# Storing the second attention layer's score columns and destination scores from the middle node stage, and the store count that its end waits for

A Trainium2 kernel in raw Bass, reviewed for correctness before it was run.

## The reference

~~~python
import numpy as np
import jax
import jax.numpy as jnp
def _softmax(x, axis=-1):
    return jax.nn.softmax(x, axis=axis)
def _gelu(x):
    return jax.nn.gelu(x, approximate=True)
def _silu(x):
    return jax.nn.silu(x)
def _sigmoid(x):
    return jax.nn.sigmoid(x)
def _layernorm(x, axis=-1, eps=1e-05):
    m = jnp.mean(x, axis=axis, keepdims=True)
    v = jnp.var(x, axis=axis, keepdims=True)
    return (x - m) / jnp.sqrt(v + eps)
def _scatter_add(tgt, idx, src, axis=0):
    return tgt.at[idx].add(src)
def _segment_sum(src, seg, n):
    return jax.ops.segment_sum(src, seg, n)
kernel_name = 'mk_gnn_preln_d4_gnn_r32_2cb539'
def setup_inputs(seed: int=0):
    np.random.seed(seed)
    _w = jnp.asarray
    def _rec_inputs():
        import jax
        import jax.numpy as jnp
        _gk = jax.random.key(seed)
        x = -0.0003713 + 1 * jax.random.normal(jax.random.fold_in(_gk, 1), (3125, 128), jnp.float32)
        src = jax.random.randint(jax.random.fold_in(_gk, 2), (50000,), 0, 3125, jnp.int32)
        dst = jax.random.randint(jax.random.fold_in(_gk, 3), (50000,), 0, 3125, jnp.int32)
        _o = jnp.argsort(dst, stable=True)
        src = src[_o]
        dst = dst[_o]
        edge_weight = jax.random.uniform(jax.random.fold_in(_gk, 13), (50000,), jnp.float32, 0.0, 1)
        return (x, src, dst, edge_weight)
    x, src, dst, edge_weight = _rec_inputs()
    def _L0_gnn_setup():
        import jax, jax.numpy as jnp
        import numpy as np
        N_NODES = 3125
        N_EDGES = 50000
        DIM_IN = 128
        DIM_OUT = 128
        key = jax.random.key(seed)
        k1, k2, k3, k4, k5, k6 = jax.random.split(key, 6)
        stdv = 1.0 / np.sqrt(DIM_OUT)
        inputs = {'input': jax.random.normal(k1, (N_NODES, DIM_IN), dtype=jnp.float32), 'edge_src': jax.random.randint(k2, (N_EDGES,), 0, N_NODES, dtype=jnp.int32), 'edge_dst': jax.random.randint(k3, (N_EDGES,), 0, N_NODES, dtype=jnp.int32), 'edge_weight': jax.random.uniform(k4, (N_EDGES,), dtype=jnp.float32), 'weight': jax.random.uniform(k5, (DIM_IN, DIM_OUT), dtype=jnp.float32, minval=-stdv, maxval=stdv), 'bias': jax.random.uniform(k6, (DIM_OUT,), dtype=jnp.float32, minval=-stdv, maxval=stdv)}
        return inputs
    _L0_gnn_all = _L0_gnn_setup()
    _L0_gnn_in = {k: v for k, v in _L0_gnn_all.items() if k in ('weight', 'bias')}
    del _L0_gnn_all
    def _L1_gnn_setup():
        import jax, jax.numpy as jnp
        import numpy as np
        N = 3125
        E = 25000
        D = 128
        OUT = 128
        key = jax.random.key(seed)
        k = jax.random.split(key, 6)
        x = jax.random.normal(k[0], (N, D), dtype=jnp.float32)
        edge_index = jax.random.randint(k[1], (2, E), 0, N, dtype=jnp.int64)
        Wl = jax.random.normal(k[2], (D, OUT), dtype=jnp.float32) / np.sqrt(D)
        bl = jax.random.normal(k[3], (OUT,), dtype=jnp.float32) * 0.01
        Wr = jax.random.normal(k[4], (D, OUT), dtype=jnp.float32) / np.sqrt(D)
        br = jax.random.normal(k[5], (OUT,), dtype=jnp.float32) * 0.01
        return {'x': x, 'edge_index': edge_index, 'Wl': Wl, 'bl': bl, 'Wr': Wr, 'br': br}
    _L1_gnn_all = _L1_gnn_setup()
    _L1_gnn_in = {k: v for k, v in _L1_gnn_all.items() if k in ('Wl', 'bl', 'Wr', 'br')}
    del _L1_gnn_all
    def _L2_gnn_setup():
        import jax, jax.numpy as jnp
        import numpy as np
        N, E, D, H, LAYERS = (50000, 25000, 128, 8, 2)
        LRELU_ALPHA = 0.2
        def _seg_softmax(logits, seg, n):
            m = jax.ops.segment_max(logits, seg, num_segments=n)
            z = jnp.exp(logits - m[seg])
            s = jax.ops.segment_sum(z, seg, num_segments=n)
            return z / jnp.maximum(s[seg], 1e-16)
        def _gat_layer(x, src, dst, W, a_src, a_dst, concat):
            n = x.shape[0]
            outs = []
            for h in range(W.shape[0]):
                Wh = x @ W[h]
                es = Wh @ a_src[h]
                ed = Wh @ a_dst[h]
                e = jax.nn.leaky_relu(es[src] + ed[dst], LRELU_ALPHA)
                att = _seg_softmax(e, dst, n)
                out = jax.ops.segment_sum(att[:, None] * Wh[src], dst, num_segments=n)
                outs.append(out)
            if concat:
                return jax.nn.elu(jnp.concatenate(outs, axis=-1))
            return jnp.mean(jnp.stack(outs, axis=0), axis=0)
        def _rel_gcn_layer(x, src, dst, w, W):
            n = x.shape[0]
            deg = jax.ops.segment_sum(w, dst, num_segments=n)
            norm = w / jnp.maximum(deg[dst], 1e-16)
            h = x @ W
            agg = jax.ops.segment_sum(norm[:, None] * h[src], dst, num_segments=n)
            return jax.nn.relu(agg)
        key = jax.random.key(seed)
        ks = jax.random.split(key, 12)
        s = 1.0 / np.sqrt(D)
        return {'x': jax.random.normal(ks[0], (N, D), dtype=jnp.float32), 'edge_index': jax.random.randint(ks[1], (2, E), 0, N, dtype=jnp.int64), 'edge_weight': jax.random.uniform(ks[2], (E,), dtype=jnp.float32), 'gat_W0': jax.random.normal(ks[3], (H, D, D // H), dtype=jnp.float32) * s, 'gat_a0_src': jax.random.normal(ks[4], (H, D // H), dtype=jnp.float32) * s, 'gat_a0_dst': jax.random.normal(ks[5], (H, D // H), dtype=jnp.float32) * s, 'gat_W1': jax.random.normal(ks[6], (H, D, D), dtype=jnp.float32) * s, 'gat_a1_src': jax.random.normal(ks[7], (H, D), dtype=jnp.float32) * s, 'gat_a1_dst': jax.random.normal(ks[8], (H, D), dtype=jnp.float32) * s, 'gcn_W0': jax.random.normal(ks[9], (D, D), dtype=jnp.float32) * s, 'gcn_W1': jax.random.normal(ks[10], (D, D), dtype=jnp.float32) * s}
    _L2_gnn_all = _L2_gnn_setup()
    _L2_gnn_in = {k: v for k, v in _L2_gnn_all.items() if k in ('gat_W0', 'gat_a0_src', 'gat_a0_dst', 'gat_W1', 'gat_a1_src', 'gat_a1_dst', 'gcn_W0', 'gcn_W1')}
    del _L2_gnn_all
    def _L3_gnn_setup():
        import jax, jax.numpy as jnp
        import numpy as np
        STEP = 10
        def _diffusion(x, edge_index, t):
            N = x.shape[0]
            self_loop = jnp.arange(N, dtype=edge_index.dtype)
            row = jnp.concatenate([edge_index[0], self_loop])
            col = jnp.concatenate([edge_index[1], self_loop])
            deg = jax.ops.segment_sum(jnp.ones_like(col, x.dtype), col, num_segments=N)
            dinv = deg ** (-0.5)
            norm = dinv[row] * dinv[col]
            t_norm = jax.nn.softmax(t, axis=0)
            def step(h, _):
                h = jax.ops.segment_sum(norm[:, None] * h[row], col, num_segments=N)
                return (h, h)
            _, hs = jax.lax.scan(step, x, None, length=STEP - 1)
            return t_norm[0] * x + jnp.einsum('kf,knf->nf', t_norm[1:], hs)
        key = jax.random.key(seed)
        k1, k2, k3, k4, k5 = jax.random.split(key, 5)
        N, E, F_in, F_out, K = (50000, 18750, 128, 128, 1)
        x = jax.random.normal(k1, (N, F_in), dtype=jnp.float32)
        edge_index = jax.random.randint(k2, (2, E), 0, N, dtype=jnp.int64)
        t = jax.random.normal(k3, (STEP, F_in), dtype=jnp.float32) * 0.1
        glorot = lambda k, shape: jax.random.uniform(k, shape, jnp.float32, -1.0, 1.0) * jnp.sqrt(6.0 / (shape[-2] + shape[-1]))
        init_weight = glorot(k4, (K, F_in, F_out))
        root_weight = glorot(k5, (1, K, F_in, F_out))
        bias = jnp.zeros((1, K, 1, F_out), dtype=jnp.float32)
        return {'x': x, 'edge_index': edge_index, 't': t, 'init_weight': init_weight, 'root_weight': root_weight, 'bias': bias}
    _L3_gnn_all = _L3_gnn_setup()
    _L3_gnn_in = {k: v for k, v in _L3_gnn_all.items() if k in ('t', 'init_weight', 'root_weight', 'bias')}
    del _L3_gnn_all
    return {'x': x, 'src': src, 'dst': dst, 'edge_weight': edge_weight, 'L0_gnn_weight': _L0_gnn_in['weight'], 'L0_gnn_bias': _L0_gnn_in['bias'], 'L1_gnn_Wl': _L1_gnn_in['Wl'], 'L1_gnn_bl': _L1_gnn_in['bl'], 'L1_gnn_Wr': _L1_gnn_in['Wr'], 'L1_gnn_br': _L1_gnn_in['br'], 'L2_gnn_gat_W0': _L2_gnn_in['gat_W0'], 'L2_gnn_gat_a0_src': _L2_gnn_in['gat_a0_src'], 'L2_gnn_gat_a0_dst': _L2_gnn_in['gat_a0_dst'], 'L2_gnn_gat_W1': _L2_gnn_in['gat_W1'], 'L2_gnn_gat_a1_src': _L2_gnn_in['gat_a1_src'], 'L2_gnn_gat_a1_dst': _L2_gnn_in['gat_a1_dst'], 'L2_gnn_gcn_W0': _L2_gnn_in['gcn_W0'], 'L2_gnn_gcn_W1': _L2_gnn_in['gcn_W1'], 'L3_gnn_t': _L3_gnn_in['t'], 'L3_gnn_init_weight': _L3_gnn_in['init_weight'], 'L3_gnn_root_weight': _L3_gnn_in['root_weight'], 'L3_gnn_bias': _L3_gnn_in['bias']}
def reference(x, src, dst, edge_weight, L0_gnn_weight, L0_gnn_bias, L1_gnn_Wl, L1_gnn_bl, L1_gnn_Wr, L1_gnn_br, L2_gnn_gat_W0, L2_gnn_gat_a0_src, L2_gnn_gat_a0_dst, L2_gnn_gat_W1, L2_gnn_gat_a1_src, L2_gnn_gat_a1_dst, L2_gnn_gcn_W0, L2_gnn_gcn_W1, L3_gnn_t, L3_gnn_init_weight, L3_gnn_root_weight, L3_gnn_bias):
    import jax
    import jax.numpy as jnp
    def _L0_gnn_ref(input, edge_src, edge_dst, edge_weight, weight, bias):
        import jax, jax.numpy as jnp
        import numpy as np
        N_NODES = 3125
        N_EDGES = 50000
        DIM_IN = 128
        DIM_OUT = 128
        support = jnp.matmul(input, weight)
        gathered = support[edge_src] * edge_weight[:, None]
        output = jax.ops.segment_sum(gathered, edge_dst, num_segments=input.shape[0])
        return output + bias
    def _L1_gnn_ref(x, edge_index, Wl, bl, Wr, br):
        import jax, jax.numpy as jnp
        import numpy as np
        N = 3125
        E = 25000
        D = 128
        OUT = 128
        n = x.shape[0]
        tgt = edge_index[0]
        nbr = edge_index[1]
        agg_sum = jax.ops.segment_sum(x[nbr], tgt, num_segments=n)
        deg = jax.ops.segment_sum(jnp.ones((edge_index.shape[1],), x.dtype), tgt, num_segments=n)
        agg = agg_sum / jnp.maximum(deg, 1.0)[:, None]
        out = jax.nn.relu(x @ Wl + bl + agg @ Wr + br)
        norm = jnp.linalg.norm(out, axis=1, keepdims=True) + 1e-06
        return out / norm
    def _L2_gnn_ref(x, edge_index, edge_weight, gat_W0, gat_a0_src, gat_a0_dst, gat_W1, gat_a1_src, gat_a1_dst, gcn_W0, gcn_W1):
        import jax, jax.numpy as jnp
        import numpy as np
        N, E, D, H, LAYERS = (50000, 25000, 128, 8, 2)
        LRELU_ALPHA = 0.2
        def _seg_softmax(logits, seg, n):
            m = jax.ops.segment_max(logits, seg, num_segments=n)
            z = jnp.exp(logits - m[seg])
            s = jax.ops.segment_sum(z, seg, num_segments=n)
            return z / jnp.maximum(s[seg], 1e-16)
        def _gat_layer(x, src, dst, W, a_src, a_dst, concat):
            n = x.shape[0]
            outs = []
            for h in range(W.shape[0]):
                Wh = x @ W[h]
                es = Wh @ a_src[h]
                ed = Wh @ a_dst[h]
                e = jax.nn.leaky_relu(es[src] + ed[dst], LRELU_ALPHA)
                att = _seg_softmax(e, dst, n)
                out = jax.ops.segment_sum(att[:, None] * Wh[src], dst, num_segments=n)
                outs.append(out)
            if concat:
                return jax.nn.elu(jnp.concatenate(outs, axis=-1))
            return jnp.mean(jnp.stack(outs, axis=0), axis=0)
        def _rel_gcn_layer(x, src, dst, w, W):
            n = x.shape[0]
            deg = jax.ops.segment_sum(w, dst, num_segments=n)
            norm = w / jnp.maximum(deg[dst], 1e-16)
            h = x @ W
            agg = jax.ops.segment_sum(norm[:, None] * h[src], dst, num_segments=n)
            return jax.nn.relu(agg)
        src, dst = (edge_index[0], edge_index[1])
        gat_params = [(gat_W0, gat_a0_src, gat_a0_dst), (gat_W1, gat_a1_src, gat_a1_dst)]
        gcn_params = [gcn_W0, gcn_W1]
        x1, x2 = (x, x)
        for i in range(LAYERS):
            W, a_s, a_d = gat_params[i]
            x1 = _gat_layer(x1, src, dst, W, a_s, a_d, concat=i != LAYERS - 1)
            x2 = _rel_gcn_layer(x2, src, dst, edge_weight, gcn_params[i])
        return jnp.maximum(x1, x2)
    def _L3_gnn_ref(x, edge_index, t, init_weight, root_weight, bias):
        import jax, jax.numpy as jnp
        import numpy as np
        STEP = 10
        def _diffusion(x, edge_index, t):
            N = x.shape[0]
            self_loop = jnp.arange(N, dtype=edge_index.dtype)
            row = jnp.concatenate([edge_index[0], self_loop])
            col = jnp.concatenate([edge_index[1], self_loop])
            deg = jax.ops.segment_sum(jnp.ones_like(col, x.dtype), col, num_segments=N)
            dinv = deg ** (-0.5)
            norm = dinv[row] * dinv[col]
            t_norm = jax.nn.softmax(t, axis=0)
            def step(h, _):
                h = jax.ops.segment_sum(norm[:, None] * h[row], col, num_segments=N)
                return (h, h)
            _, hs = jax.lax.scan(step, x, None, length=STEP - 1)
            return t_norm[0] * x + jnp.einsum('kf,knf->nf', t_norm[1:], hs)
        y = _diffusion(x, edge_index, t)
        out = jnp.einsum('nf,kfg->kng', y, init_weight)
        out = out + jnp.einsum('nf,kfg->kng', y, root_weight[0])
        out = out + bias[0]
        out = jax.nn.relu(out)
        return out.mean(axis=0)
    edge_index = jnp.stack([src, dst])
    h = jnp.maximum(_layernorm(x, axis=-1), 0.0)
    x = x + _L0_gnn_ref(h, src, dst, edge_weight, L0_gnn_weight, L0_gnn_bias)
    h = jnp.maximum(_layernorm(x, axis=-1), 0.0)
    x = x + _L1_gnn_ref(h, edge_index, L1_gnn_Wl, L1_gnn_bl, L1_gnn_Wr, L1_gnn_br)
    h = jnp.maximum(_layernorm(x, axis=-1), 0.0)
    x = x + _L2_gnn_ref(h, edge_index, edge_weight, L2_gnn_gat_W0, L2_gnn_gat_a0_src, L2_gnn_gat_a0_dst, L2_gnn_gat_W1, L2_gnn_gat_a1_src, L2_gnn_gat_a1_dst, L2_gnn_gcn_W0, L2_gnn_gcn_W1)
    h = jnp.maximum(_layernorm(x, axis=-1), 0.0)
    x = x + _L3_gnn_ref(h, edge_index, L3_gnn_t, L3_gnn_init_weight, L3_gnn_root_weight, L3_gnn_bias)
    return x
_drawn_inputs = setup_inputs
def setup_inputs(seed=0):
    import zlib
    import numpy as np
    out = dict(_drawn_inputs(seed))
    spreads = {'L3_gnn_bias': (0.0, 0.317)}
    factors = {'L0_gnn_bias': 2.738,
     'L1_gnn_bl': 200.0,
     'L1_gnn_br': 200.0,
     'L2_gnn_gat_a0_src': 198.825,
     'L2_gnn_gat_a0_dst': 200.0,
     'L2_gnn_gat_a1_src': 200.0,
     'L2_gnn_gat_a1_dst': 200.0,
     'L3_gnn_t': 43.495,
     'L1_gnn_Wr': 2.679,
     'L1_gnn_Wl': 4.204}
    for name, (base, spread) in spreads.items():
        noise = np.random.default_rng([zlib.crc32(name.encode()), seed]).standard_normal(out[name].shape)
        drawn = base * np.exp(spread * noise) if base else spread * noise
        out[name] = jnp.asarray(drawn.astype(out[name].dtype))
    for name, factor in factors.items():
        out[name] = (out[name] * factor).astype(out[name].dtype)
    return out
~~~

## The kernel before

This version passed the check below.

Parts that the change does not touch are left out, as marked.

~~~python
from contextlib import ExitStack
import concourse.bass as bass
from concourse import mybir
F32, BF16 = mybir.dt.float32, mybir.dt.bfloat16
F32R = mybir.dt.float32r
I32, U32, I16 = mybir.dt.int32, mybir.dt.uint32, mybir.dt.int16
ALU = mybir.AluOpType
ACT = mybir.ActivationFunctionType
AX_X = mybir.AxisListType.X
AX_XY = mybir.AxisListType.XY
P = 128
D = 128
N = 3125
NB = -(-N // P)
NP = NB * P
E = 50000
NC = 392
WIN = 16
H = 8
BC = 8
NBATCH = NC // BC
BIG = 1e30
STEPS = 10
GUARD = 5000
WORDS = 53200
CW = NB * NP // 2
SMALL, LARGE = 2.0 ** -110, 2.0 ** 110
# ... lines 28 to 88 left out
def build(nc, a, out):
    ctx = ExitStack()
    with ctx:
        sem = lambda name: ctx.enter_context(nc.semaphore(name))
        arena_at = -(-nc.sbuf_base // 32) * 32
        arena = ctx.enter_context(nc.sbuf_tensor("arena", [P, WORDS], F32))
        banks = ctx.enter_context(nc.psum_tensor("banks", [P, 8, 512], F32))
# ... lines 96 to 112 left out
        def dram(name, shape, dt=F32):
            return nc.dram_tensor(name, shape, dt).ap()
# ... lines 115 to 117 left out
        gat0_table = dram("gat0_table", [NP, D + H])
        gat1_table = dram("gat1_table", [NP, 2 * D + H])
        value_table = dram("value_table", [NP, 2 * D + H])
        ed_table = [dram(f"ed_table{i}", [NP, H]) for i in range(2)]
        adj_rows = dram("adj_rows", [P, CW])
        turned_rows = dram("turned_rows", [P, NP])
# ... lines 124 to 138 left out
        SRC = keep.get([NC], I32)
        REL = keep.get([NC])
        WT = keep.get([NC])
        FI = keep.get([NC], I32)
        SHARED = keep.get([NC])
        FLAG = keep.get([1], I32)
        keep_end = keep.word
        C = at(0, [NB, NP], BF16)
        CF = at(0, [CW])
        ACC0 = at(keep_end, [NP])
        AGG = at(keep_end, [NP])
        odeg = at(keep_end + NP + NB * 3 * D // 2, [NB])
        ACC = at(0, [H + 1, NP])
        ACC2 = at(0, [2, NP])
        SACC = at(keep_end, [NP], parts=3 * (H + 1))
        ring_at = (H + 1) * NP
        X1, X2 = at(ring_at, [NB, D]), at(ring_at + NP, [NB, D])
        node_at = keep_end + NP
        gat = [{k: a[f"L2_gnn_{v}"] for k, v in (("W", f"gat_W{i}"), ("src", f"gat_a{i}_src"), ("dst", f"gat_a{i}_dst"))}
# ... lines 158 to 170 left out
        ln_var, ln_std = Signal(sem("ln_var")), Signal(sem("ln_std"))
        tables_stored = Signal(sem("tables_stored"))
        node_signals = [node_tail, node_weights, node_x, *node_rows, node_turned, node_copied, node_product, node_added, node_made, *node_stored,
                        ln_var, ln_std, tables_stored]
        NG = len(groups())
        def gather(e, into, table, index):
# ... lines 177 to 188 left out
        T = NC // P + 1
# ... lines 190 to 232 left out
        def setup():
# ... lines 234 to 239 left out
            FB = s0.get([NC])
# ... lines 241 to 409 left out
        CUTS = [0, 5, 10, 15, 20, NB]
        PIECES_SAVED = 16 * (len(CUTS) - 1)
        ADJ = PIECES_SAVED + 16
        loops_made, l1_counted = sem("loops_made"), sem("l1_counted")
        loops_at = 51200
        NLOW = 12
        QUAD = 4
# ... lines 417 to 425 left out
        TURN = 27
        NCOUNTED = NB - 2
# ... lines 428 to 441 left out
        NODES = [Node(b) for b in range(NB)]
        FIRST_LATE = next(b for b in range(NB) if NODES[b].slot + 32 > NC)
        QUARTERS = [(b, q) for b in range(FIRST_LATE) for q in range(NLOW // QUAD)]
        def layer0_edges(early):
            s2 = Space(at, L0_at)
            R, RX, RBANK = L0_RING, 4, 4
            W1 = WIN + 1
            CC = NB * W1
            CS = W1 + CC
            G = s2.get([R, D])
            BY_HI_D = s2.get([RX, CC + 3], BF16)
            BY_LO = s2.get([RX, P], BF16)
            SH = s2.get([4, NB + 1])
            S = s2.get([2, BC, W1])
            columns = s2.get([CC + 1], I16)
            LO, KEY = s2.get([NC]), s2.get([NC])
            STEP = s2.get([NC], I32)
# ... lines 459 to 462 left out
            LOI, HII, HI = temp.get([NC], I32), temp.get([NC], I32), temp.get([NC])
            CT = [at(CT_at + k * QUAD * P // 2, [QUAD * P], BF16) for k in range(2)]
            windows_in = lambda c: banks[:, c % RBANK, 0:CS].rearrange("p (b w) -> p b w", w=W1)
            OUT = banks[:, 7, 0:D]
# ... lines 467 to 474 left out
            LAST = max(NC + 3, max(n.slot for n in NODES) + 17)
# ... lines 476 to 765 left out
        def layer1_sums(begin, early):
            early.weights = node_weights.use(early.landed)
            AHEAD = 6
            ONE = NB - 1
# ... lines 770 to 778 left out
            CT = [at(CT_at, [QUAD * P], BF16), at(CT_at + QUAD * P // 2, [QUAD * P], BF16), at(CT3_at, [QUAD * P], BF16)]
# ... lines 780 to 880 left out
        def layer1_nodes(begin):
            X = at(keep_end + NP, [NB, D])
# ... lines 883 to 984 left out
        def layer1_tables(begin, early):
            ROW = 2 * D + 2 * H
            GR = groups()
# ... lines 988 to 999 left out
            turned, copied = node_turned.use(NG), node_copied.use(NG)
            stored, tabled = node_stored[0].use(16 * NG), tables_stored.use(32 * NG)
            ln_in, ln_out = ln_var.use(NG), ln_std.use(NG)
            def landed(e):
# ... lines 1004 to 1007 left out
            def sp(e):
# ... lines 1009 to 1013 left out
                for g, (b0, n) in enumerate(GR):
# ... lines 1015 to 1017 left out
                    e.dma_start(blocks(value_table)[:, b0:b0 + n, :], T0[:, b0:b0 + n, 0:2 * D + H]).then_inc(tabled.sem, 16)
                    e.dma_start(blocks(ed_table[0])[:, b0:b0 + n, :], T0[:, b0:b0 + n, 2 * D + H:]).then_inc(tabled.sem, 16)
            def pe(e):
                def turn_rows(g):
# ... lines 1022 to 1202 left out
        def scores(i, turn, Hn, V, ES, space, begin):
            K = D // H if i == 0 else D
# ... lines 1205 to 1239 left out
            def dve(e):
# ... lines 1241 to 1252 left out
                for g, (b0, n) in enumerate(groups()):
                    k = g % 2
                    e.wait_ge(product.sem, product.at(g + 1))
                    e.tensor_copy(ES[:, b0:b0 + n, :], banks[:, 4 + k, 0:n * 2 * H].rearrange("p (b s) -> p b s", s=2 * H)).then_inc(added.sem, 1)
            return Stage(sp=sp, act=act, dve=dve, pe=pe, done=done)
        def layer2_tables0(begin):
            H2 = at(keep_end, [NB, D])
            space = Space(at, keep_end + NP)
            V, ES = space.get([2 * H]), space.get([NB, 2 * H])
            inner = scores(0, 0, H2, V, ES, space, begin)
            stored = tables_stored.use(48)
            def sp(e):
                inner.sp(e)
                inner.done(e)
                e.dma_start(blocks(gat0_table)[:, :, 0:D], H2).then_inc(stored.sem, 16)
                e.dma_start(blocks(gat0_table)[:, :, D:D + H], ES[:, :, 0:H]).then_inc(stored.sem, 16)
                e.dma_start(blocks(ed_table[0]), ES[:, :, H:2 * H]).then_inc(stored.sem, 16)
            def done(e):
                e.wait_ge(stored.sem, stored.at(48))
# ... lines 1272 to 1281 left out
        SLOTS, AFTER, LEAD, PER = 10, 11, 2, 3
        def layer2_edges(i, begin, nodes):
            table, row = value_table if i == 0 else gat1_table, 2 * D + H
            acc, GROUPS = (ACC2, 2) if i == 0 else (ACC, H + 1)
            space = Space(at, node_at)
            RB = 5
            RING = RB * BC
            G = at(ring_at, [RING, row])
            R4, R3, RS, RE, RO = 4, 3, 7, 3, 5
            OH = [space.get([BC, WIN + 1], BF16) for _ in range(RO)]
            OHW = [space.get([BC * WIN], BF16) for _ in range(2)]
            OT = [space.get([P]) for _ in range(2)]
            EDR = [space.get([H]) for _ in range(RE)]
            BD = [space.get([BC, H]) for _ in range(2)]
            DLI = [space.get([P + 2], I32, 64) for _ in range(2)]
            DLF = [space.get([P + 2], parts=64) for _ in range(2)]
            EQ = [space.get([P + 1], parts=64) for _ in range(2)]
            MF, MN = ([space.get([P], parts=64) for _ in range(R3)] for _ in range(2))
            Z = [space.get([64]) for _ in range(2)]
            ZT = [space.get([P], parts=64) for _ in range(R3)]
            FW = space.get([P], parts=64)
            ML = [space.get([P], parts=64) for _ in range(R4)]
            MM = space.get([P], parts=64)
            DF = [space.get([P], parts=64) for _ in range(2)]
            A = [space.get([BC, H + 1]) for _ in range(R3)]
            if i:
                S = [space.get([H + 1, WIN + 1]) for _ in range(RS)]
            else:
                OHF, OHV = ([space.get([BC, WIN + 1]) for _ in range(R3)] for _ in range(2))
            AP = [space.get([BC, 3, H + 1], BF16) for _ in range(R3)]
            RST = space.get([BC, H + 1])
            SH = [space.get([GROUPS]) for _ in range(2)]
            SHW = [space.get([1], parts=3 * (H + 1)) for _ in range(2)]
            assert space.word <= end_weights_at
            HS = PER * WIN + 1
            PS = GROUPS * HS
            NGR = -(-NC // PER)
            last_of = lambda g: min(PER * g + PER, NC) - 1
            NBK = 4 if i else 5
# ... lines 1321 to 1340 left out
            def sp(e):
                begin(e)
                first = Windows(e, FI, f"e2w_{i}")
                for b in range(NBATCH):
# ... lines 1345 to 1353 left out
                    for j in range(BC):
                        e.dma_start(EDR[b % RE][j * WIN:(j + 1) * WIN, :], first.rows(ed_table[i], b * BC + j)).then_inc(of_windows[b % RE], 16)
                    ap = bass.AP(tensor=dst_flat.tensor, offset=b * BC * P, ap=[[P, BC], [0, H], [1, P + 2]])
                    if b >= 2:
# ... lines 1358 to 1621 left out
                    k3 = b % R3
                    e.wait_ge(e2_a, nb0 + b + 1)
                    e.wait_ge(e2_less, nb0 + b + 1)
                    if i == 0:
                        e.activation(OHF[k3], OH[b % RO], ACT.Copy)
                    e.activation(AP[k3][:, :, 0, :], A[k3], ACT.Copy).then_inc(e2_hi, 1)
                def keep_shared(g):
                    c = last_of(g)
                    e.wait_ge(e2_mm, nc0 + c + 1)
                    if g >= 2:
                        e.wait_ge(e2_shared, sh0 + g - 1)
                    e.activation(SH[g % 2], sums_in(c)[:, :, WIN], ACT.Copy)
                    e.activation(SHW[g % 2], weights_in(c)[:, WIN:WIN + 1], ACT.Copy).then_inc(e2_kept, 1)
                def store(c):
                    if c % BC == 0:
                        first.load(c)
                    if c % PER == 0 and c:
                        e.wait_ge(e2_shared, sh0 + c // PER)
                    if c:
                        e.wait_ge(e2_acc, nc0 + c)
                    else:
                        e.wait_ge(e2_zero, i + 1)
                    e.activation(first.of(acc, c), sums_in(c)[:, :, 0:WIN], ACT.Copy).then_inc(e2_acc, 1)
                    if c:
                        e.wait_ge(e2_sacc, nc0 + c)
                    e.activation(first.of(SACC, c), weights_in(c)[:, 0:WIN], ACT.Copy).then_inc(e2_sacc, 1)
                for p in range(NBATCH + 4):
                    for q in range(SLOTS):
                        c = sums_at.get(SLOTS * p + q)
                        if c is not None:
                            if c % PER == 0 and c:
                                keep_shared(c // PER - 1)
                            if c >= 7:
                                store(c - 7)
                        if q == 0 and p < NBATCH:
                            windows_alone(p)
                        if q == 2 and p < NBATCH:
                            turned(p)
                        if i:
                            nodes.act_at(e, p, q)
                        if q == 6 and 2 <= p < NBATCH + 2:
                            expo(p - 2)
                        if q == 9 and p < NBATCH:
                            logits_turned(p)
                        if q == 9 and 2 <= p < NBATCH + 2:
                            turned_back(p - 2)
                            high_part(p - 2)
                whole = PER * (NGR - 1)
                for c in range(NC - 7, whole):
                    store(c)
                keep_shared(NGR - 1)
                for c in range(whole, NC):
                    store(c)
                first.free()
            return Stage(sp=sp, act=act, pool=pool, dve=dve, pe=pe)
        def l2_edges0_done(e):
            e.wait_ge(e2_sacc, NC)
        def l2_edges1_done(e):
            e.wait_ge(e2_sacc, 2 * NC)
        ws_turned = sem("ws_turned")
        m0_low, m0_exp = sem("m0_low"), sem("m0_exp")
        def weight_sums_pe(e, rows):
            for b in range(NB):
                x = e.matmul(banks[:, 0, b * (H + 1):(b + 1) * (H + 1)], SACC[0:rows, b * P:(b + 1) * P], add_parts[0:rows, :], start=True, stop=True)
            x.then_inc(ws_turned, 1)
        def weight_sums_dve(e, i, SV):
            e.wait_ge(ws_turned, i + 1)
            dve_own.do(e.tensor_scalar_max(SV, banks[:, 0, 0:NB * (H + 1)].rearrange("p (b h) -> p b h", h=H + 1), 1e-16))
            dve_own.settle(e)
            dve_own.do(e.reciprocal(SV, SV))
        def layer2_nodes0(begin, rows, turn=0):
            K = D // H
            space = Space(at, node_at)
            SV = space.get([NB, H + 1])
            Wg, Wc = space.get([H, K]), space.get([D])
            EX = space.get([NB, D])
            V = at(node_at, [2 * H])
            ES = at(node_at + 2 * H, [NB, 2 * H])
            weights, product, added, made = node_weights.use(32), node_product.use(NG), node_added.use(NG), node_made.use(1)
            def sp(e):
                begin(e)
                e.dma_start(Wg, gat[0]["W"].rearrange("h f k -> f h k")).then_inc(weights.sem, 16)
                e.dma_start(Wc, a["L2_gnn_gcn_W0"]).then_inc(weights.sem, 16)
            def pe(e):
                begin(e)
                weight_sums_pe(e, rows)
                e.wait_ge(weights.sem, weights.at(32))
                for g, (b0, n) in enumerate(groups()):
                    k = g % 2
                    if g >= 2:
                        e.wait_ge(added.sem, added.at(g - 1))
                    for q in range(n):
                        b = b0 + q
                        for h in range(H):
                            e.matmul(banks[:, 2 + k, q * D + h * K:q * D + (h + 1) * K], ACC[:, h, b * P:(b + 1) * P], Wg[:, h, :], start=True, stop=True)
                        x = e.matmul(banks[:, 4 + k, q * D:(q + 1) * D], ACC[:, H, b * P:(b + 1) * P], Wc, start=True, stop=True)
                    x.then_inc(product.sem, 1)
            def dve(e):
                do, settle = dve_own.do, lambda: dve_own.settle(e)
                begin(e)
                weight_sums_dve(e, 0, SV)
                settle()
                for g, (b0, n) in enumerate(groups()):
                    k = g % 2
                    e.wait_ge(product.sem, product.at(g + 1))
                    e.tensor_tensor(X1[:, b0:b0 + n, :].rearrange("p b (h k) -> p b h k", h=H),
                                    banks[:, 2 + k, 0:n * D].rearrange("p (b h k) -> p b h k", h=H, k=K),
                                    SV[:, b0:b0 + n, 0:H].unsqueeze(3).broadcast_to([P, n, H, K]), ALU.mult)
                    e.tensor_tensor(X2[:, b0:b0 + n, :], banks[:, 4 + k, 0:n * D].rearrange("p (b f) -> p b f", f=D),
                                    SV[:, b0:b0 + n, H:H + 1].broadcast_to([P, n, D]), ALU.mult).then_inc(added.sem, 1)
                e.wait_ge(added.sem, added.at(NG))
                e.tensor_scalar_min(EX, X1, 0.0).then_inc(m0_low, 1)
                do(e.tensor_scalar_max(X2, X2, 0.0))
                e.wait_ge(m0_exp, 1)
                do(e.tensor_scalar_add(EX, EX, -1.0))
                settle()
                e.scalar_tensor_tensor(X1, X1, 0.0, EX, ALU.max, ALU.add).then_inc(made.sem, 1)
            def act(e):
                e.wait_ge(m0_low, 1)
                e.activation(EX, EX, ACT.Exp).then_inc(m0_exp, 1)
            def x1_made(e):
                e.wait_ge(made.sem, made.at(1))
            stored = tables_stored.use(64)
            def done(e):
                e.wait_ge(stored.sem, stored.at(64))
            inner = scores(1, turn, X1, V, ES, Space(at, node_at + 2 * H * (NB + 1)), x1_made)
            def sp_all(e):
                sp(e)
                inner.sp(e)
                inner.done(e)
                e.dma_start(blocks(gat1_table)[:, :, 0:D], X1).then_inc(stored.sem, 16)
                e.dma_start(blocks(gat1_table)[:, :, D:D + H], ES[:, :, 0:H]).then_inc(stored.sem, 16)
                e.dma_start(blocks(gat1_table)[:, :, D + H:], X2).then_inc(stored.sem, 16)
                e.dma_start(blocks(ed_table[1]), ES[:, :, H:2 * H]).then_inc(stored.sem, 16)
            def pe_all(e):
                pe(e)
                inner.pe(e)
            def act_all(e):
                act(e)
                inner.act(e)
            def dve_all(e):
                dve(e)
                inner.dve(e)
            return Stage(sp=sp_all, act=act_all, dve=dve_all, pe=pe_all, done=done)
        def layer2_mid(begin):
            space = Space(at, 2 * NP, ring_at)
            W = space.get([H, D])
            AV, PR = space.get([2, H * D]), space.get([2, H * D])
            V, ES, SV = space.get([2 * H]), space.get([NB, 2 * H]), space.get([NB, H + 1])
            EX = [space.get([4, D]) for _ in range(2)]
            HT = [space.get([4 * D]) for _ in range(2)]
            K = D // H
            spans = groups()
            product, turned, scored = node_product.use(NG), node_turned.use(NG), node_tail.use(NG)
            copied, added, made = node_copied.use(NG), node_added.use(NG), node_made.use(NG)
            stored = tables_stored.use(16 * (2 * NG + 2))
            def done(e):
                e.wait_ge(stored.sem, stored.at(16 * (2 * NG + 2)))
            def scores_out(e):
                e.wait_ge(added.sem, added.at(NG))
            def sp(e):
                e.wait_ge(adj_saved, ADJ)
                e.dma_start(W, gat[1]["W"].rearrange("h f k -> f h k")).then_inc(sc_w, 16)
                for j, k in enumerate(("src", "dst")):
                    e.dma_start(AV[:, j, :], gat[1][k].rearrange("h k -> (h k)").partition_broadcast(P)).then_inc(sc_a, 16)
                begin(e)
                for g, (b0, n) in enumerate(spans):
                    e.wait_ge(m0_exp, g + 1)
                    e.dma_start(blocks(gat1_table)[:, b0:b0 + n, D + H:], X2[:, b0:b0 + n, :]).then_inc(stored.sem, 16)
                    e.wait_ge(made.sem, made.at(g + 1))
                    e.dma_start(blocks(gat1_table)[:, b0:b0 + n, 0:D], X1[:, b0:b0 + n, :]).then_inc(stored.sem, 16)
                scores_out(e)
                e.dma_start(blocks(gat1_table)[:, :, D:D + H], ES[:, :, 0:H]).then_inc(stored.sem, 16)
                e.dma_start(blocks(ed_table[1]), ES[:, :, H:2 * H]).then_inc(stored.sem, 16)
            def pe(e):
                begin(e)
                weight_sums_pe(e, 3 * (H + 1))
                def rows(g):
                    b0, n = spans[g]
                    k = g % 2
                    if g >= 2:
                        e.wait_ge(m0_low, g - 1)
                        e.wait_ge(m0_exp, g - 1)
                    for q in range(n):
                        b = b0 + q
                        e.transpose(banks[:, 2 + k, q * D:(q + 1) * D], ACC2[:, 0, b * P:(b + 1) * P], ident)
                        x = e.transpose(banks[:, 4 + k, q * D:(q + 1) * D], ACC2[:, 1, b * P:(b + 1) * P], ident)
                    x.then_inc(product.sem, 1)
                def turn(g):
                    b0, n = spans[g]
                    e.wait_ge(made.sem, made.at(g + 1))
                    if g >= 2:
                        e.wait_ge(copied.sem, copied.at(g - 1))
                    for q in range(n):
                        x = e.transpose(banks[:, 6 + g % 2, q * P:(q + 1) * P], X1[:, b0 + q, :], ident)
                    x.then_inc(turned.sem, 1)
                def score(g):
                    b0, n = spans[g]
                    k = g % 2
                    e.wait_ge(copied.sem, copied.at(g + 1))
                    e.wait_ge(sc_vec, 1)
                    e.wait_ge(m0_low, 1)
                    if g >= 2:
                        e.wait_ge(added.sem, added.at(g - 1))
                    for q in range(n):
                        x = e.matmul(banks[:, k, q * 2 * H:(q + 1) * 2 * H], HT[k][:, q * P:(q + 1) * P], V, start=True, stop=True)
                    x.then_inc(scored.sem, 1)
                for g in range(NG + 3):
                    if g < NG:
                        rows(g)
                    if 2 <= g < NG + 2:
                        turn(g - 2)
                    if g >= 3:
                        score(g - 3)
            def act(e):
                e.wait_ge(sc_scaled, 1)
                def rectified(g):
                    b0, n = spans[g]
                    e.wait_ge(product.sem, product.at(g + 1))
                    for q in range(n):
                        e.activation(X2[:, b0 + q, :], banks[:, 4 + g % 2, q * D:(q + 1) * D], ACT.Relu, scale=SV[:, b0 + q, H:H + 1])
                def expo(g):
                    b0, n = spans[g]
                    e.wait_ge(m0_low, g + 1)
                    ex = EX[g % 2][:, 0:n, :]
                    e.activation(ex, ex, ACT.Exp).then_inc(m0_exp, 1)
                def copy(g):
                    b0, n = spans[g]
                    k = g % 2
                    e.wait_ge(turned.sem, turned.at(g + 1))
                    if g >= 2:
                        e.wait_ge(scored.sem, scored.at(g - 1))
                    e.activation(HT[k][:, 0:n * P], banks[:, 6 + k, 0:n * P], ACT.Copy).then_inc(copied.sem, 1)
                for g in range(NG + 2):
                    if g < NG:
                        rectified(g)
                        expo(g)
                    if g >= 2:
                        copy(g - 2)
            def dve(e):
                do, settle = dve_own.do, lambda: dve_own.settle(e)
                e.wait_ge(sc_w, 16)
                e.wait_ge(sc_a, 32)
                do(e.tensor_tensor(PR, W.rearrange("p h k -> p (h k)").unsqueeze(1).broadcast_to([P, 2, H * D]), AV, ALU.mult))
                settle()
                e.tensor_reduce(V, PR.rearrange("p a (h k) -> p (a h) k", k=D), AX_X, ALU.add).then_inc(sc_vec, 1)
                begin(e)
                e.wait_ge(ws_turned, 1)
                do(e.tensor_scalar_max(SV, banks[:, 0, 0:NB * (H + 1)].rearrange("p (b h) -> p b h", h=H + 1), 1e-16))
                settle()
                e.reciprocal(SV, SV).then_inc(sc_scaled, 1)
                e.wait_ge(sc_scaled, 1)
                def scale(g):
                    b0, n = spans[g]
                    ex = EX[g % 2][:, 0:n, :]
                    e.wait_ge(product.sem, product.at(g + 1))
                    do(e.tensor_tensor(X1[:, b0:b0 + n, :].rearrange("p b (h k) -> p b h k", h=H),
                                       banks[:, 2 + g % 2, 0:n * D].rearrange("p (b h k) -> p b h k", h=H, k=K),
                                       SV[:, b0:b0 + n, 0:H].unsqueeze(3).broadcast_to([P, n, H, K]), ALU.mult))
                    if g >= 2:
                        e.wait_ge(made.sem, made.at(g - 1))
                    settle()
                    e.tensor_scalar_min(ex, X1[:, b0:b0 + n, :], 0.0).then_inc(m0_low, 1)
                def finish(g):
                    b0, n = spans[g]
                    ex, x1 = EX[g % 2][:, 0:n, :], X1[:, b0:b0 + n, :]
                    e.wait_ge(m0_exp, g + 1)
                    do(e.tensor_scalar_add(ex, ex, -1.0))
                    settle()
                    e.scalar_tensor_tensor(x1, x1, 0.0, ex, ALU.max, ALU.add).then_inc(made.sem, 1)
                def keep(g):
                    b0, n = spans[g]
                    e.wait_ge(scored.sem, scored.at(g + 1))
                    e.tensor_copy(ES[:, b0:b0 + n, :], banks[:, g % 2, 0:n * 2 * H].rearrange("p (b s) -> p b s", s=2 * H)).then_inc(added.sem, 1)
                for g in range(NG + 3):
                    if g < NG:
                        scale(g)
                    if 1 <= g < NG + 1:
                        finish(g - 1)
                    if g >= 3:
                        keep(g - 3)
            return Stage(sp=sp, act=act, dve=dve, pe=pe, done=done), scores_out
        m1_summed = sem("m1_summed")
        adj_back = [sem("adj_back0"), sem("adj_back1")]
        def layer2_nodes1(begin, rows):
            space = Space(at, node_at)
            SV = space.get([NB, H + 1])
            Wg, Wc = space.get([H, D]), space.get([D])
            PR = [space.get([H, D]) for _ in range(2)]
            C2 = space.get([NB, D])
            ln_at = node_at + NB * (H + 1)
            weights, x_in, product, added = node_weights.use(32), node_x.use(16), node_product.use(NB), node_added.use(NB)
            made, stored = node_made.use(1), node_stored[0].use(32)
            ln = layer_norm_of()
            def done(e):
                e.wait_ge(stored.sem, stored.at(32))
            def sp(e):
                begin(e)
                e.dma_start(Wg, gat[1]["W"].rearrange("h f k -> f h k")).then_inc(weights.sem, 16)
                e.dma_start(Wc, a["L2_gnn_gcn_W1"]).then_inc(weights.sem, 16)
                e.dma_start(X1, blocks(x_rows)).then_inc(x_in.sem, 16)
                e.wait_ge(made.sem, made.at(1))
                e.dma_start(blocks(x_rows), X1).then_inc(stored.sem, 16)
                e.dma_start(blocks(h_rows), X2).then_inc(stored.sem, 16)
            def pe(e):
                begin(e)
                weight_sums_pe(e, rows)
                e.wait_ge(weights.sem, weights.at(32))
                for b in range(NB):
                    k = b % 2
                    if b >= 2:
                        e.wait_ge(added.sem, added.at(b - 1))
                    for h in range(H):
                        e.matmul(banks[:, 2 + 2 * k + h // 4, (h % 4) * D:(h % 4 + 1) * D], ACC[:, h, b * P:(b + 1) * P], Wg[:, h, :], start=True, stop=True)
                    e.matmul(banks[:, 6 + k, 0:D], ACC[:, H, b * P:(b + 1) * P], Wc, start=True, stop=True).then_inc(product.sem, 1)
            def act(e):
                layer_norm_act(e, ln, Space(at, ln_at))
            def dve(e):
                do, settle = dve_own.do, lambda: dve_own.settle(e)
                begin(e)
                weight_sums_dve(e, 1, SV)
                settle()
                do(e.tensor_scalar_mul(SV[:, :, 0:H], SV[:, :, 0:H], 1.0 / H))
                settle()
                for b in range(NB):
                    k = b % 2
                    e.wait_ge(product.sem, product.at(b + 1))
                    if b >= 2:
                        e.wait_ge(m1_summed, b - 1)
# ... lines 1951 to 1953 left out
                    settle()
                    e.tensor_reduce(X2[:, b, :], PR[k].rearrange("p h f -> p f h"), AX_X, ALU.add).then_inc(m1_summed, 1)
                e.wait_ge(m1_summed, NB)
                do(e.tensor_tensor(X2, X2, C2, ALU.max))
                e.wait_ge(x_in.sem, x_in.at(16))
                settle()
                do(e.tensor_tensor(X1, X1, X2, ALU.add))
                settle()
                layer_norm_dve(e, ln, X1, X2, Space(at, ln_at)).then_inc(made.sem, 1)
            return Stage(sp=sp, act=act, dve=dve, pe=pe, done=done)
        t_loaded, t_less, t_exp, t_norm, t_spread, t_made = (sem(f"t_{k}") for k in ("loaded", "less", "exp", "norm", "spread", "made"))
# ... lines 1965 to 1968 left out
        HALFW = 448
        RANGES = [(0, 2 * HALFW), (2 * HALFW, 2 * HALFW), (4 * HALFW, 2 * HALFW), (6 * HALFW, HALFW)]
        TILES = 8
# ... lines 1972 to 1974 left out
        UW = (NB - 1) * 2 * D + D
# ... lines 1976 to 1978 left out
        TB = at(tb_at, [STEPS, D])
# ... lines 1980 to 1985 left out
        Y = at(tables_at, [NB, D])
# ... lines 1987 to 2020 left out
        LAST, HALF = NB - 1, P // 2
# ... lines 2022 to 2033 left out
        PIECES = [tuple(range(0, 14, 2)), tuple(range(18, 24)), tuple(range(1, 18, 2)), (24,), (14, 16)]
        SOURCES = PIECES[0] + PIECES[1][:2] + PIECES[2] + PIECES[1][2:] + PIECES[3] + PIECES[4]
        RETURNED = {sb: j for j, piece in enumerate(PIECES) for sb in piece}
        class EndNodes:
            EARLY = NB - 2
            SPANS = [(b, 4) for b in range(0, 20, 4)] + [(20, NB - 20)]
            NS = len(SPANS)
            LOW = slice(0, 4)
            def __init__(self):
# ... lines 2043 to 2048 left out
                NS = self.NS
# ... lines 2050 to 2058 left out
                self.groups_end = {p: b // 4 for p, b in self.ends.items() if b % 4 == 3 and b < 20}
                self.raw, self.weighed = node_tail.use(NB), tables_stored.use(NB)
                late = [(b, k) for b in (NB - 2, NB - 1) for k in range(5)]
                self.late_steps = {n - 2: step for n, step in enumerate(late)}
# ... lines 2063 to 2121 left out
            def weigh(self, e, b):
                SV = self.SV[b % 2]
# ... lines 2124 to 2247 left out
        def layer2_end(ends):
            LATE = (NB - 2, NB - 1)
            G_LATE = ends.NS - 1
# ... lines 2251 to 2290 left out
        LAG = 6
        END = NB - LAG
# ... lines 2293 to 2301 left out
        def diffusion(begin, ends):
            VISITS = visits()
            PIECE = [(s, sb, r) for s, sb, ranges in VISITS for r in ranges]
            FULL = 4 * NB
            FIRST = [sum(len(v[2]) for v in VISITS[:i]) for i in range(len(VISITS))]
            COUNT = len(PIECE)
            AHEAD = 5
# ... lines 2309 to 2314 left out
            PAIRS = [(b, min(2, NB - b)) for b in range(0, NB, 2)]
            pair_at = {4 * (j + 4) + 3: j for j in range(len(PAIRS))}
            TURNS = [(0, 0, 4, 0), (0, 4, 3, 1), (1, 7, 4, 2), (1, 11, 3, 3), (2, 14, 4, 4), (2, 18, 3, 7), (3, 21, 4, 6)]
            NT = len(TURNS)
# ... lines 2319 to 2323 left out
            GROUPS = [(0, 0, 4, 7), (0, 4, 3, 0), (1, 7, 4, 1), (1, 11, 3, 2), (2, 14, 4, 3), (2, 18, 3, 4), (3, 21, 4, 5)]
            group_at = {FULL * last + place: g for g, place in enumerate((*places[0:4], range_end[2] + 2, range_end[2] + 4))}
            NGS = len(GROUPS)
# ... lines 2327 to 2331 left out
            TX = [space.get([D]) for _ in range(3)]
            DG = [space.get([P]) for _ in range(4)]
            HS = [space.get([2 * P]) for _ in range(3)]
            W = [at(turned_at + k * 2 * HALFW, [2 * HALFW]) for k in range(2)]
            space = Space(at, U_at, U_at + END * 2 * D)
            XR = space.get([NB, D])
            XO = [space.get([4, D]) for _ in range(2)]
            space = Space(at, tn_at + STEPS + 2)
            Wi, Bi = space.get([D]), space.get([D])
            DEAD = FULL * last + 4 * -(-NB // 2)
# ... lines 2342 to 2618 left out
        def output(begin):
# ... lines 2620 to 2622 left out
            YT = [at(tables_at + NB * 3 * D // 2 + k * 4 * D, [4 * D]) for k in range(2)]
            XO = [at(tables_at + NB * 3 * D // 2 + (2 + k) * 4 * D, [4, D]) for k in range(2)]
# ... lines 2625 to 2687 left out
        KI, GI, DI = (low.get([1], I32) for _ in range(3))
        WV, KF, DUMP, CNT, MARK = (low.get([1]) for _ in range(5))
        EQA, TRI, PRA = (low.get([P]) for _ in range(3))
        GR = low.get([2 * D + H])
        EDG, ZG, MG = (low.get([H]) for _ in range(3))
        COLS = (H + 1) * D + H + 1
        VA, CUR = low.get([COLS]), low.get([COLS])
# ... lines 2695 to 2700 left out
        HX, UA, DG = any_space.get([NB, D]), any_space.get([NB, D]), any_space.get([NB])
# ... lines 2702 to 2722 left out
        def pass_pool(e, kind, i):
            table, cols, key, other = pass_of(kind, i)
            att, row = (gat0_table, D + H) if i == 0 else (gat1_table, 2 * D + H)
            def landed(instruction, to=None):
                instruction.then_inc(pool_landed, 16)
# ... lines 2728 to 2732 left out
            with e.Fori(0, NC):
# ... lines 2734 to 2737 left out
                if kind in (MAXIMA, ATTENTION):
                    landed(gather(e, GR[:, 0:row], att, GI))
                    landed(gather(e, EDG, ed_table[i], KI), turn_dve)
                    my(e, turn_pool)
                if kind == ATTENTION:
# ... lines 2743 to 3086 left out
def kernel(**inputs):
# ... lines 3088 to 3093 left out
    for name in inputs:
        v = _np.ascontiguousarray(inputs[name])
        arrays[f"in_{name}"] = v
        args[name] = nc.dram_tensor(f"in_{name}", v.shape, _mybir.dt.from_np(v.dtype), kind="ExternalInput").ap()
    out = nc.dram_tensor("out", [N, D], F32, kind="ExternalOutput").ap()
# ... lines 3099 to 3102 left out
~~~

## The change

The middle stage of layer 2 used to hold back the attention scores until all node groups were scored, then send them to `gat1_table` and `ed_table[1]` in two whole-table DMAs. The new `sp` stores each group's slice of `ES` as soon as the vector engine has copied that group out of PSUM, three trips behind the feature rows, which matches the skew of the `pe` and `dve` loops. The end of the stage now waits for four DMAs per group, so the long store at the tail is spread under the compute of later groups.

~~~diff
--- before.py
+++ after.py
@@ -1773,27 +1773,31 @@
             K = D // H
             spans = groups()
             product, turned, scored = node_product.use(NG), node_turned.use(NG), node_tail.use(NG)
             copied, added, made = node_copied.use(NG), node_added.use(NG), node_made.use(NG)
-            stored = tables_stored.use(16 * (2 * NG + 2))
+            stored = tables_stored.use(16 * 4 * NG)
             def done(e):
-                e.wait_ge(stored.sem, stored.at(16 * (2 * NG + 2)))
+                e.wait_ge(stored.sem, stored.at(16 * 4 * NG))
             def scores_out(e):
                 e.wait_ge(added.sem, added.at(NG))
             def sp(e):
                 e.wait_ge(adj_saved, ADJ)
                 e.dma_start(W, gat[1]["W"].rearrange("h f k -> f h k")).then_inc(sc_w, 16)
                 for j, k in enumerate(("src", "dst")):
                     e.dma_start(AV[:, j, :], gat[1][k].rearrange("h k -> (h k)").partition_broadcast(P)).then_inc(sc_a, 16)
                 begin(e)
-                for g, (b0, n) in enumerate(spans):
-                    e.wait_ge(m0_exp, g + 1)
-                    e.dma_start(blocks(gat1_table)[:, b0:b0 + n, D + H:], X2[:, b0:b0 + n, :]).then_inc(stored.sem, 16)
-                    e.wait_ge(made.sem, made.at(g + 1))
-                    e.dma_start(blocks(gat1_table)[:, b0:b0 + n, 0:D], X1[:, b0:b0 + n, :]).then_inc(stored.sem, 16)
-                scores_out(e)
-                e.dma_start(blocks(gat1_table)[:, :, D:D + H], ES[:, :, 0:H]).then_inc(stored.sem, 16)
-                e.dma_start(blocks(ed_table[1]), ES[:, :, H:2 * H]).then_inc(stored.sem, 16)
+                for g in range(NG + 3):
+                    if g < NG:
+                        b0, n = spans[g]
+                        e.wait_ge(m0_exp, g + 1)
+                        e.dma_start(blocks(gat1_table)[:, b0:b0 + n, D + H:], X2[:, b0:b0 + n, :]).then_inc(stored.sem, 16)
+                        e.wait_ge(made.sem, made.at(g + 1))
+                        e.dma_start(blocks(gat1_table)[:, b0:b0 + n, 0:D], X1[:, b0:b0 + n, :]).then_inc(stored.sem, 16)
+                    if g >= 3:
+                        b0, n = spans[g - 3]
+                        e.wait_ge(added.sem, added.at(g - 2))
+                        e.dma_start(blocks(gat1_table)[:, b0:b0 + n, D:D + H], ES[:, b0:b0 + n, 0:H]).then_inc(stored.sem, 16)
+                        e.dma_start(blocks(ed_table[1])[:, b0:b0 + n, :], ES[:, b0:b0 + n, H:2 * H]).then_inc(stored.sem, 16)
             def pe(e):
                 begin(e)
                 weight_sums_pe(e, 3 * (H + 1))
                 def rows(g):
~~~

## The check

The check is the build for the chip, then a run in the instruction-level simulator with its race detector on. The run must end, and the outputs must be finite and agree with the reference within bounds. The ways it can end:

A. it passes
B. a data race: two accesses to the same memory (SBUF, PSUM or DRAM) that nothing orders, a PSUM bank conflict among them
C. a semaphore race: a wait that different increments can meet, or an increment or clear that is not ordered with a wait and can change what the wait sees
D. deadlock or hang: instructions wait on each other for ever, whether the build finds the cycle, the simulator stops, or the run times out
E. NaN or inf turns up in an output or on the way
F. wrong values: finite, but they differ from the reference by more than the check allows
G. a read of memory that was never written or still holds another tile's data, or an access out of bounds
H. the build refuses the kernel: no space, an operand or instruction that the hardware rules do not allow, or a check of the builder such as low-precision accumulation
I. the chip stops the program with an error

## The review, before the run

Only the SP program of `layer2_mid`, the size of its `stored` use and the total that its `done` waits for change. With N = 3125, NB is 25. The 4-block buffers such as `EX` and `HT` suggest groups of four blocks, so NG is taken as 7, the last group holding one block. The argument holds for any NG.

**Store count.** The loop runs `for g in range(NG + 3)`, ten trips.
- Trips 0 to 6 issue the X2 and X1 stores, 14 DMAs.
- Trips 3 to 9 issue the two `ES` stores for groups 0 to 6, another 14.
- That is 28 DMAs of 16, or 448. `tables_stored.use(16 * 4 * NG)` reserves 448 and `done` waits for 448.

The only wait on this use is for the full total, so no subset of completions can satisfy it. Later users such as `tables_stored.use(NB)` in `EndNodes` take their base through `use`, not from a literal. Other semaphores already count well past these values; `e2_sacc` reaches 784.

**ES, written by DVE and read by the DMAs.** `keep(g)` copies `ES[:, b0:b0 + n, :]` and increments `added` on that copy. In trip g, SP waits `added.at(g - 2)`, the (g-2)-th copy, which is group g-3. It then reads exactly `spans[g - 3]`. At g = 3 this is `at(1)` with group 0, and at g = 9 it is `at(7)` with group 6. There is no off-by-one.

While DVE writes a later group, the DMA reads a different run of 16-word rows, so the bytes are disjoint. Only DVE increments `added` in this stage, in program order, and PE already waits on intermediate values of it.

**X1 and X2.** The waits on `m0_exp` and `made` and the slices are unchanged.

**DRAM.** The columns 0:D, D:D+H and D+H: of `gat1_table` are disjoint, as are the row blocks of different groups. The old version also left these column stores unordered among themselves. `ed_table[1]` is now written in disjoint row blocks, the same form that `layer1_tables` uses for `ed_table[0]`. Edge-stage readers need both tables complete, and `done` still covers every store.

**Reuse of ES and the rings.** `ES` sits in space from `2 * NP` to `ring_at`, inside the later `ACC`. `X1` and `X2` sit under the edge ring `G`. Release of these still depends on `done`, which covers all reads. `scores_out` keeps its meaning. An engine that starts after it sees the `ES` reads issued no later than before, so no ordering is lost there. SP's last wait is still `added.at(NG)`, so it enters the next stage knowing as much as before.

**Deadlock.** SP now waits for `added` 1 before it stores rows of group 4. No wait of PE, ACT or DVE inside this stage names `stored`, so SP cannot hold them up. The chain for `keep(0)` closes without SP:
- `finish(0)` gives `made` 1.
- `turn(0)` and `copy(0)` follow in trip 2.
- `score(0)` and `keep(0)` follow in trip 3.

The loads of W and AV that feed `sc_vec` are issued before the new loop.

**Shapes and rules.** Each source slice is [P, n, H] and each destination is [P, n, H] fp32. The last group with n = 1 already occurs in the X1 stores and in `layer1_tables`. Rebinding `b0, n` inside a trip is harmless, since each DMA follows its own binding. The DMAs involve neither a cast nor PSUM. The descriptor payload is the same 32-byte runs as before, split over more DMAs.

**Numerics.** The values stored are unchanged.

The place that deserves the least trust is the unseen code around `tables_stored` and `scores_out`: a caller that assumed the old total of 256, or that reused `ES` without `done`. The `use`/`at` pattern argues against the first, and the old version's clean run argues against the second.

Chances: A 95%, B 1.5%, C 1%, D 0.5%, E 0.2%, F 0.6%, G 0.4%, H 0.6%, I 0.2%.

Forecast: A.

## The result

The version passed the check. It also gave the right result on a Trainium2 chip.

## Which parts matter

Each of these was run through the same check:

- the change without its part at lines 1777 to 1779 (from `stored = tables_stored.use(16 * (2 * NG + 2))`) of the kernel before: failed with a semaphore race ("SemaphoreRace: Pool (I-34659) waits for semaphore $116 tables_stored >= 480, which can be met by SP (I-2484) (incremented it to 240), SP (I-2486) (incremented it to 256), SP (I-2488) (incremented it to 272), SP (I-2490) (incremented it to 288), SP (I-2492) (incremented it to 304), SP (I-2494) (incremented it to 320), SP (I-2496) (incremented it to 336), SP (I-2498) (incremented it to 352), SP (I-2500) (incremented it to 368), SP (I-2501) (incremented it to 384), SP (I-2503) (incremented it to 400), SP (I-2505) (incremented it to 416), SP (I-2507) (increm")
- the change without its part at lines 1788 to 1795 (from `for g, (b0, n) in enumerate(spans):`) of the kernel before: deadlocked ("DeadlockException: Deadlock detected! / simulate(): machine quiescent with 5 timeline(s) still parked — deadlock: /   core 0 I-22793: parked on SemWait { wait: SyncWait { sync_type: semaphore, id: 116, ant_name: Some("tables_stored"), wait_mode: sem_ge_imm, wait_value: Some(672), wait_reg: None }, receive_overhead_ns: 4 }")

## Why

The change passed because the number of stores and the number waited for moved together, and because each new store waits for the copy that fills its slice.

**The store count.** Two tool numbers fix the values.
- The deadlocked run waits for 672. The racing run waits for 480.
- The difference, 192, equals `16 * 4 * NG` minus `16 * (2 * NG + 2)` only for NG = 7. Both waits therefore start from a base of 224.
- The new loop issues two row stores in each of trips 0 to 6 and two `ES` stores in each of trips 3 to 9. That is 28 DMAs of 16, which is 448, and 224 + 448 = 672.

The wait needs every one of the 28 completions, so no subset can meet it.

**Old count with the new loop.** With `stored = tables_stored.use(16 * (2 * NG + 2))` kept, Pool waited for 480 while the stores ran on to 672. Sixteen completions out of 28 could meet that wait, in any mixture, and the tool reported a semaphore race.

Its list matches the loop. It starts at 240, which is 224 + 16. The ninth and tenth entries, 368 and 384, are adjacent instructions I-2500 and I-2501. They are the two `ES` stores of trip 3, which have no wait between them.

**New count with the old loop.** In the order of the stages the stores of `sp` come first, and the wait in `done` follows in a later consumer. The old loop issues 14 row stores and two whole-table stores, 256 in all, so the semaphore stops at 480. The waiter needs 672 and no instruction is left to supply the missing 192. The tool found it parked on `wait_value: Some(672)`.

**ES.** `keep` increments `added` on the copy itself. SP waits `e.wait_ge(added.sem, added.at(g - 2))` and then stores `spans[g - 3]`. At g = 3 that is the first copy and group 0. At g = 9 it is the seventh copy and group 6. Waiting for `added.at(g - 3)` would let SP read a slice before its copy (not run). Ending the loop at `range(NG)` would drop the `ES` stores of groups 4 to 6, and `done` would never be met (not run).

**No cycle through SP.** In trips 3 to 6, SP first waits for `made.at(g + 1)`. The vector engine gives it in `finish(g)`, in its trip g + 1, after `keep(g - 3)` in its trip g. The new wait therefore asks for something that comes earlier in the vector engine's program. Trips 7 to 9 wait on `added` alone, and the stage's PE, ACT and DVE programs do not wait on `stored`.

**DRAM.** The three column ranges of `gat1_table` and the row blocks of each group are disjoint. The racing run shows Pool waiting for the total that `done` names; the `begin` of the other readers stands in omitted lines.

**Not settled.** The index of the `added` wait was not tested alone. The callers of `scores_out` and `done` stand in omitted lines; for them the evidence is the passing runs, in the simulator and on the chip, and the Pool wait in the tool's message. No timing is shown.

## On a chip

This version also gave the right result on a Trainium2 chip, so the simulator pass is not the only evidence. The Trainium skill's "DMA: Bandwidth & Descriptors" says that the engines of a DMA finish independently and that only the full count means the data has landed, so a partial count such as 480 out of 672 might still come out right in some chip runs (not run). The same page says that transfers under 512 B are read-modify-writes; one good chip result does not cover every timing of the 32-byte `ES` runs beside their neighbouring columns.

## The review in hindsight

The forecast was right. The deciding step was the count: "That is 28 DMAs of 16, or 448", set against the `use` and the wait in `done`, with the remark that a wait for the full total cannot be met by a subset. The two runs with a part left out failed exactly along that line, one by a subset and one by a total never reached. The review inferred NG = 7 from buffer shapes, and the tool's 480 and 672 confirm it.

The mapping of `added.at(g - 2)` to `spans[g - 3]` was checked at both ends of the loop, and the chain to `keep(0)` was followed without SP. A shorter proof was available for trips 3 to 6: `made.at(g + 1)` already lies behind `keep(g - 3)` in the vector engine's order.

One sentence is loose: "An engine that starts after it sees the `ES` reads issued no later than before, so no ordering is lost there". Issue time does not order the completion of a DMA. What has to protect a reuse of `ES` is `done`, as the review says just before.

## What to carry to other kernels

When one large DMA is split into several, recount the increments over every trip and change the final wait in the same edit. A total that is too small becomes a wait that some subset of completions can meet, and one that is too large is a hang where no instruction is left to supply the missing count; both were shown by runs here. For a store skewed behind the compute, match the awaited count to the slice at the first and the last trip, and check that the loop runs long enough to drain.
